# A change to a kernel

A Trainium2 kernel in raw Bass. Each change is traced through the code before it is run; then its result is given, and at the end why.

## The inputs

From the reference program:

~~~python
kernel_name = 'mk_xattn_ffn_d1_seqx_r4_fa3e8d'
~~~

The reference program's inputs, by name, type and shape:

~~~text
x: float32 [8, 256, 512]
fside_S2_0: float32 [256]
ctx_2048: float32 [8, 256, 512]
L0_xattn_k: float32 [32, 512]
L0_ffn_gate_w: float32 [8, 512]
L0_ffn_shared_wg: float32 [704, 512]
L0_ffn_shared_wu: float32 [704, 512]
L0_ffn_shared_wd: float32 [512, 704]
L0_ffn_exp_wg: float32 [8, 352, 512]
L0_ffn_exp_wu: float32 [8, 352, 512]
L0_ffn_exp_wd: float32 [8, 512, 352]
~~~

## The kernel

This version passes the check below. Parts that the changes do not touch are left out, as marked.

~~~python
from contextlib import ExitStack
import concourse.bass as bass
from concourse import mybir
ALU = mybir.AluOpType
ACT = mybir.ActivationFunctionType
AX_X = mybir.AxisListType.X
F32 = mybir.dt.float32
F16 = mybir.dt.float16
I32 = mybir.dt.int32
U32 = mybir.dt.uint32
P = 128
B, S, L = 8, 256, 512
NH = 8
H = S // NH
LB = L // P
HG = 8
G = H // HG
RG = HG * NH
TG = B * RG
Q = TG // P
T = B * S
COLS = B * NH * NH
E = 8
FF = 352
FK = -(-FF // P)
SFF = 704
SM = -(-SFF // P)
HALF = SFF % P
SH_GU = LB * 2 * SFF
SH_W = SH_GU + SM * L
SH_PIECE = 1024
SH_PIECES = -(-SH_W // SH_PIECE)
EX_W = 2 * LB * FF + FK * L
EX_PARTS = 4
EX_PIECE = EX_W // EX_PARTS
TILES = 2 * T // P + E - 1
EROWS = T + P
TROWS = E * EROWS + P
RING = 4
EPS = 1e-5
ROUTE_SCALE = 2.5
WS = 256.0
SLOTS = -(-TILES // RING) * RING
CONST_W = 4 * P + 20 + SLOTS + Q + 1
KREV = L + P
def xattn_moe(nc, x, ctx, ctx_hidden, skip, krev, gate_w, shared_w, expert_w, consts, table0, zeros, out):
    scaled = nc.dram_tensor("scaled_filters", [H, KREV], F32).ap()
# ... lines 48 to 51 left out
    pair_rows = nc.dram_tensor("pair_rows", [TROWS, L], F32).ap()
    table = nc.dram_tensor("pair_table", [TROWS, 2], I32).ap()
    with ExitStack() as stack:
        def sb(name, shape, dt):
            return stack.enter_context(nc.sbuf_tensor(name, shape, dt))
        def sem(name):
            return stack.enter_context(nc.semaphore(name))
        ps = stack.enter_context(nc.psum_tensor("banks", [P, 8, 512], F32))
        arena = sb("arena", [P, E * EX_W], F32)
        place = [0]
        def carve(words):
            place[0] += words
            return arena[:, place[0] - words:place[0]]
        kv = [carve(LB * COLS) for _ in range(2)]
        kvh = [carve(LB * COLS // 2).bitcast(F16) for _ in range(2)]
# ... lines 67 to 90 left out
        skipped = hm
        hTh = sb("hTh", [P, SM, TG], F16)
        hTl = sb("hTl", [P, SM, TG], F16)
        stages = sb("stages", [P, 2 * EX_PIECE], F32)
        stage = [stages[:, 0:EX_PIECE], stages[:, EX_PIECE:2 * EX_PIECE],
                 x_tok[1].rearrange("p q l -> p (q l)")[:, 0:EX_PIECE], mixT[:, 0:EX_PIECE]]
        early = [e * EX_W + EX_W for e in range(3)]
        def raw_piece(e, c):
            if isinstance(e, int) and 1 <= e <= 2:
                return arena[:, early[e] + c * EX_PIECE:early[e] + (c + 1) * EX_PIECE]
            return stage[c]
        kept = [stages[:, 0:Q * L].rearrange("p (q l) -> p q l", q=Q)] * 2 + [ctx_tok, normed]
        con = sb("con", [P, CONST_W], F32)
        ident, block8, before, ones = (con[:, i * P:(i + 1) * P] for i in range(4))
# ... lines 105 to 163 left out
        stage_in = [sem(f"stage_in{i}") for i in range(RING)]
        early_in = [[sem(f"early_in{e}{c}") for c in range(EX_PARTS)] for e in range(1, 3)]
        init_done = sem("init_done")
        base_stored = sem("base_stored")
# ... lines 168 to 206 left out
        hm_done = sem("hm_done")
        hh_ready = sem("hh_ready")
        hl_ready = sem("hl_ready")
        down_ready = sem("down_ready")
        base_ready = sem("base_ready")
        piece_h = sem("piece_h")
        shared_l = sem("shared_l")
        piece_l = sem("piece_l")
        gate_split_h = sem("gate_split_h")
        gate_split_l = sem("gate_split_l")
        tiles_ready = sem("tiles_ready")
        dve_step = sem("dve_step")
        pool_passed = sem("pool_passed")
        r_gu = sem("r_gu")
        r_silu = sem("r_silu")
        r_hm = sem("r_hm")
        r_xT = sem("r_xT")
        r_xh = sem("r_xh")
        r_xl = sem("r_xl")
        r_hT = sem("r_hT")
        r_hh = sem("r_hh")
        r_hl = sem("r_hl")
        r_down = sem("r_down")
        r_y = sem("r_y")
        bank = [ps[:, i, :] for i in range(8)]
        GATE, UP = bank[4], bank[5]
        def turns_of(name, g):
            if name == "prep":
                for q in range(Q):
                    yield tokT_done, Q * g + q + 1
                for q in range(Q):
                    yield skip_done, Q * g + q + 1
            elif name == "out":
                for q in range(Q):
                    yield x1_done, Q * g + q + 1
            elif name == "xf":
                for q in range(Q):
                    yield xfl_ready, Q * g + q + 1
                yield score_ready, g + 1
            elif name == "rank":
                yield rank_used, g + 1
        turn_order = [("prep", 0)]
        for g in range(G):
            turn_order += [("out", g - 1), ("xf", g - 1)] if g > 0 else []
            turn_order += [("rank", g - 1)] if 0 < g < G - 1 else []
            turn_order += [("prep", g + 1)] if g < G - 1 else []
        turn_order += [("out", G - 1), ("rank", G - 2), ("xf", G - 1), ("rank", G - 1)]
        turn_read = [t for name, g in turn_order for t in turns_of(name, g)]
        def turn_bank(name, g, k):
            n = sum(len(list(turns_of(*w))) for w in turn_order[:turn_order.index((name, g))])
            return bank[6 + (n + k) % 2]
        def backwards(v):
            return bass.AP(v.tensor, v.offset + L - 1, [v.ap[0], [-1, L]])
        def heads(v):
            return v.rearrange("p (a r) -> p a r", r=RG)
        def shared_width(i):
            return min(SH_PIECE, SH_W - i * SH_PIECE) if isinstance(i, int) else SH_PIECE
        def shared_piece(i, down, gate_up):
            down_pieces = d_n // SH_PIECE
            if isinstance(i, int) and i < down_pieces:
                return down[:, i * SH_PIECE:(i + 1) * SH_PIECE]
            return gate_up[:, bass.ds((i - down_pieces) * SH_PIECE, shared_width(i))]
        def half_tile(m):
            return isinstance(m, int) and m == 0
        def pieces_after(m):
            first = EX_PARTS * 2 + 3 * (m - 1)
            return [divmod(i, EX_PARTS) for i in range(first, min(first + 3, EX_PARTS * 5)) if m > 0]
        block = stack.enter_context(nc.Block())
        @block.sync
        def _(sp):
            def load_filter(s, par):
                sp.dma_start(filt_raw[par], filters[bass.ds(s, 1), :, :].rearrange("o p l -> (o p) l")
                             ).then_inc(filt_in[par], 16)
            def next_filter(s, par):
                sp.wait_ge(fl_ready, s - 1)
                load_filter(s, par)
            def load_rows(dst, src, done):
                for b2 in range(2):
                    sp.dma_start(dst[b2 * RG:(b2 + 1) * RG, :, :],
                                 src.rearrange("(q t) r l -> t r q l", t=2)[b2]).then_inc(done, 16)
            def load_context(g):
                sp.wait_ge(skip_done, Q * g)
                load_rows(ctx_tok, ctx_rows[g], ctx_in[g])
            def load_hidden(g):
                sp.dma_start(cT[g % 2], ctx_hidden[g]).then_inc(cT_in[g], 16)
            def store(dst, src, done):
                for b2 in range(2):
                    sp.dma_start(dst.rearrange("(q t) r l -> t r q l", t=2)[b2],
                                 src[b2 * RG:(b2 + 1) * RG, :, :]).then_inc(done, 16)
            def load_shared(i, par):
                sp.dma_start(stage[par][:, 0:SH_PIECE], shared_w[:, bass.ds(i * SH_PIECE, SH_PIECE)]
                             ).then_inc(stage_in[par], 16)
            def next_shared(i, par):
                sp.wait_ge(shared_l, i - 1)
                load_shared(i, par)
            def load_piece(e, c):
                done = early_in[e - 1][c] if isinstance(e, int) and 1 <= e <= 2 else stage_in[c]
                sp.dma_start(raw_piece(e, c), expert_w[bass.ds(e, 1), :, c * EX_PIECE:(c + 1) * EX_PIECE]
                             .rearrange("e p n -> (e p) n")).then_inc(done, 16)
            def load_expert(e):
                before = 0 if isinstance(e, int) and e == 3 else e - 1
                for c in range(EX_PARTS):
                    sp.wait_ge(piece_l, before * EX_PARTS + c + 1)
                    load_piece(e, c)
            load_rows(x_tok[0], x_rows[0], x_in[0])
            sp.dma_start(con[:], consts).then_inc(const_in, 16)
            sp.dma_start(filt_all, krev).then_inc(filt_all_in, 16)
            load_hidden(0)
            sp.dma_start(skip_col[:], skip).then_inc(small_in, 16)
            sp.dma_start(gate_raw[:], gate_w).then_inc(small_in, 16)
            load_rows(ctx_tok, ctx_rows[0], ctx_in[0])
            sp.wait_ge(filt_scaled, 1)
            sp.dma_start(scaled, filt_all).then_inc(filt_stored, 16)
            sp.wait_ge(filt_stored, 16)
            load_filter(0, 0)
            load_filter(1, 1)
            sp.wait_ge(ctx_in[0], 32)
            load_rows(x_tok[1], x_rows[1], x_in[1])
            load_shared(0, 0)
            load_shared(1, 1)
            sp.dma_start(table, table0).then_inc(init_done, 16)
            sp.dma_start(pair_rows[E * EROWS:TROWS, :], zeros).then_inc(init_done, 16)
            sp.dma_start(out[T:T + P, :], zeros).then_inc(init_done, 16)
            for g in range(G):
                s0 = g * HG
                next_filter(s0 + 2, 0)
                next_filter(s0 + 3, 1)
                if g == 0:
                    next_shared(2, 0)
                    load_hidden(1)
                elif g < G - 1:
                    if g >= 2:
                        sp.wait_ge(base_stored, 32 * (g - 1))
# ... lines 340 to 343 left out
                if g > 0:
                    if g == 1:
                        sp.wait_ge(shared_l, SH_PIECES)
                    elif g == 2:
                        sp.wait_ge(rows_sent, 16 * 2 * Q)
                    sp.wait_ge(xf_ready, Q * g)
# ... lines 350 to 354 left out
                if g == 0:
                    load_context(1)
                with sp.Fori(0, 2 if g < G - 1 else 1) as j:
                    for u in range(2):
                        next_filter(s0 + 6 + 2 * j + u, u)
# ... lines 360 to 369 left out
            sp.wait_ge(mix_done, H)
            for c in range(EX_PARTS):
                load_piece(1, c)
            sp.wait_ge(outT_ready, Q * G)
            load_piece(0, 3)
            for c in range(EX_PARTS):
                load_piece(2, c)
            load_expert(3)
            sp.wait_ge(base_ready, Q * (G - 1))
            store(out_rows[G - 2], x_tok[(G - 2) % 3], base_stored)
            with sp.Fori(4, E - 1) as e:
                load_expert(e)
            def load_tile(t, slot):
                r = sp.value_load(tile_row[0:1, bass.ds(t, 1)], min_val=0, max_val=TROWS - P)
                sp.dma_start(xg[slot], pair_rows[bass.ds(r, P), :]).then_inc(rows_in[slot], 16)
                sp.dma_start(ids[slot][:], table[bass.ds(r, P), :]).then_inc(ids_in[slot], 16)
# ... lines 386 to 393 left out
            store(out_rows[G - 1], x_tok[(G - 1) % 3], base_stored)
            with sp.Fori(0, TILES // RING - 1) as j:
                for u in range(RING):
                    sp.wait_ge(added, 16 * (j * RING + u + 1))
                    load_tile(RING + j * RING + u, u)
            for t in range(TILES // RING * RING, TILES):
                sp.wait_ge(added, 16 * (t - RING + 1))
                load_tile(t, t % RING)
            sp.wait_ge(base_stored, 32 * G)
            sp.wait_ge(init_done, 48)
            sp.wait_ge(added, 16 * TILES)
        @block.gpsimd
        def _(pool):
            def outer(s, h, g, par):
                v = heads(vT[g % 2])[:, :, bass.ds(h * NH, NH)]
                c = heads(cT[g % 2])[:, :, bass.ds(h * NH, NH)]
                shape = [P, LB * B, NH, NH]
                nc.gpsimd.tensor_tensor(kv[par].rearrange("p (a i j) -> p a i j", i=NH, j=NH),
                                        v[:, :, :, None].to_broadcast(shape), c[:, :, None, :].to_broadcast(shape),
                                        ALU.mult).then_inc(kv_ready, 1)
            def inverse_root(n):
                pool.wait_ge(var_ready, n + 1)
                nc.gpsimd.tensor_tensor(rstd[:], var_eps[:], minus_half, ALU.pow).then_inc(rstd_ready, 1)
            def place(q, k):
                return bass.IndirectOffsetOnAxis(ap=row[:, q, k:k + 1], axis=0)
            def send_rows(g):
                pool.wait_ge(pair_ready, g + 1)
                if g < G - 1:
                    pool.wait_ge(rows_kept, 16 * (g + 1))
                for q in range(Q):
                    for k in range(2):
                        nc.gpsimd.indirect_dma_start(out=pair_rows, out_offset=place(q, k), in_=kept[g][:, q, :],
                                                     in_offset=None).then_inc(rows_sent, 16)
            def send_pads():
                for e in range(E):
                    behind = bass.IndirectOffsetOnAxis(ap=pad_row[:, e:e + 1], axis=0)
                    nc.gpsimd.indirect_dma_start(out=pair_rows, out_offset=behind, in_=normed[:, 0, :],
                                                 in_offset=None).then_inc(pads_sent, 16)
            def send_pairs():
                for q in range(Q):
                    for k in range(2):
                        nc.gpsimd.indirect_dma_start(out=table, out_offset=place(q, k), in_=pair[:, q, k, :],
                                                     in_offset=None).then_inc(pairs_stored, 16)
            def filter_low(s, par):
                pool.wait_ge(fh_ready, s + 1)
                nc.gpsimd.tensor_tensor(fl[par], backwards(filt_raw[par]), fh[par], ALU.subtract).then_inc(fl_ready, 1)
            def piece(i, par):
                width = shared_width(i)
                pool.wait_ge(piece_h, i + 1)
                nc.gpsimd.tensor_tensor(shared_piece(i, d_l, gu_l), stage[par][:, 0:width], shared_piece(i, d_h, gu_h),
                                        ALU.subtract).then_inc(shared_l, 1)
# ... lines 445 to 453 left out
            for g in range(G):
                s0 = g * HG
                pool.wait_ge(kvl_ready, s0 + 1)
                outer(s0 + 2, 2, g, 0)
                inverse_root(2 * g if g > 0 else 1)
                filter_low(s0 + 2, 0)
                if g == 0:
# ... lines 461 to 464 left out
                if g == 0:
                    piece(2, 0)
                elif g >= 2:
                    send_pairs()
                with pool.Fori(0, 2) as j:
                    for u in range(2):
                        pool.wait_ge(kvl_ready, s0 + 3 + 2 * j + u)
# ... lines 472 to 484 left out
                if g == 0:
                    piece(7, 1)
                    piece(8, 0)
                    pool.wait_ge(init_done, 48)
                elif g < G - 1:
                    send_rows(g - 1)
            inverse_root(2 * G - 1)
# ... lines 492 to 496 left out
            def add_tile(t, slot):
                pool.wait_ge(r_y, t + 1)
                if not isinstance(t, int) or t > 0:
                    pool.wait_ge(added, 16 * t)
                pool.sem_inc(pool_passed, 1)
                pool.wait_ge(base_stored, 32 * G)
                nc.gpsimd.indirect_dma_start(
                    out=out, out_offset=bass.IndirectOffsetOnAxis(ap=ids[slot][:, 0:1], axis=0),
                    in_=yg[slot], in_offset=None, compute_op=ALU.add).then_inc(added, 16)
            add_tile(0, 0)
            with pool.Fori(0, (TILES - 3) // RING) as j:
                for u in range(1, RING + 1):
                    add_tile(RING * j + u, u % RING)
            for t in range(TILES - 2, TILES):
                add_tile(t, t % RING)
        @block.tensor
        def _(pe):
            turn = [0]
            def take():
                k = turn[0]
                turn[0] += 1
                if k >= 2:
                    pe.wait_ge(*turn_read[k - 2])
                return bank[6 + k % 2]
            def split_products(dst, w, x, n, first=0, end=None):
                for k in range(first, end or n):
                    (wh, wl), (xh, xl) = w(k), x(k)
                    nc.tensor.matmul(dst, wh, xh, start=(k == 0), stop=False)
                    nc.tensor.matmul(dst, wh, xl, start=False, stop=False)
                    last = nc.tensor.matmul(dst, wl, xh, start=False, stop=(k == n - 1))
                return last
            def convolve(s, par, first=False):
                pe.wait_ge(kvl_ready, s + 1)
                pe.wait_ge(fl_ready, s + 1)
                for n in range(LB):
                    if not first:
                        pe.wait_ge(prod_done, LB * s - LB + 1 + n)
                    last = split_products(
                        bank[n],
                        lambda m: (fh[par][:, (n - m) * P:(n - m + 1) * P], fl[par][:, (n - m) * P:(n - m + 1) * P]),
                        lambda m: (kvh[par][:, m * COLS:(m + 1) * COLS], kvl[par][:, m * COLS:(m + 1) * COLS]), n + 1)
                    last.then_inc(conv_ready, 1)
            def transpose_tile(dst, src, done):
                for lb in range(LB):
                    last = nc.tensor.transpose(dst[:, lb * P:(lb + 1) * P], src(lb), ident)
                last.then_inc(done, 1)
            def prepare(g):
                for q in range(Q):
                    t = take()
                    pe.wait_ge(v_ready, Q * g + q + 1)
                    transpose_tile(t, lambda lb: normed[:, q, lb * P:(lb + 1) * P], tokT_ready)
            def skip_sum(g, q):
                t = take()
                pe.wait_ge(skip_ready, Q * g + q + 1)
                nc.tensor.matmul(t, block8, skipped[:], start=True, stop=True).then_inc(skipsum_ready, 1)
            def mix_out(g):
                pe.wait_ge(mix_done, HG * (g + 1))
                for q in range(Q):
                    transpose_tile(take(), lambda lb: mixT[:, lb * TG + q * P:lb * TG + (q + 1) * P], outT_ready)
            def normed_out(g, q):
                t = take()
                pe.wait_ge(xf_ready, Q * g + q + 1)
                transpose_tile(t, lambda lb: normed[:, q, lb * P:(lb + 1) * P], xfT_ready)
            def logits(g):
                t = take()
                pe.wait_ge(xfl_ready, Q * (g + 1))
                pe.wait_ge(gate_split_l, 1)
                for q in range(Q):
                    last = split_products(
                        t[:, q * E:(q + 1) * E],
                        lambda lb: (xfh[:, lb, q * P:(q + 1) * P], xfl[:, lb, q * P:(q + 1) * P]),
                        lambda lb: (gate_h[:, lb * E:(lb + 1) * E], gate_l[:, lb * E:(lb + 1) * E]), LB)
                last.then_inc(logit_ready, 1)
            def ranks(g):
                t = take()
                pe.wait_ge(picked_ready, g + 1)
                for q in range(Q + 1):
                    for k in range(q):
                        last = nc.tensor.matmul(t[:, q * E:(q + 1) * E], ones, picked[:, k, :],
                                                start=(k == 0), stop=(k == Q - 1))
                    if q < Q:
                        nc.tensor.matmul(t[:, q * E:(q + 1) * E], before, picked[:, q, :], start=(q == 0), stop=True)
                last.then_inc(rank_ready, 1)
            def gate_up(g, m, banks=(GATE, UP), ahead=0):
                pe.wait_ge(hm_done, SM * g + m + 1 - ahead)
                if g > 0:
                    pe.wait_ge(base_ready, Q * g)
                for half, dst in enumerate(banks[0:1] if half_tile(m) else banks):
                    def weights(lb):
                        c = bass.ds(lb * 2 * SFF + half * (SFF - HALF) + m * P, P)
                        return gu_h[:, c], gu_l[:, c]
                    last = split_products(dst, weights, lambda lb: (xfh[:, lb, :], xfl[:, lb, :]), LB)
                last.then_inc(gu_ready, 1)
            def down(g, q):
                if q >= 2:
                    pe.wait_ge(base_ready, Q * g + q - 1)
                rows = [slice(0, HALF if half_tile(k) else P) for k in range(SM)]
                terms = (bank[4 + q % 2],
                         lambda k: (hTh[rows[k], k, q * P:(q + 1) * P], hTl[rows[k], k, q * P:(q + 1) * P]),
                         lambda k: (d_h[rows[k], k * L:(k + 1) * L], d_l[rows[k], k * L:(k + 1) * L]), SM)
                if q == 0:
                    pe.wait_ge(hm_done, SM * (g + 1) + (1 if g < G - 1 else 0))
                    pe.wait_ge(hl_ready, SM * (g + 1) - 1)
                    split_products(*terms, end=SM - 1)
                    pe.wait_ge(hl_ready, SM * (g + 1))
                    last = split_products(*terms, first=SM - 1)
                else:
                    last = split_products(*terms)
                last.then_inc(down_ready, 1)
            pe.wait_ge(const_in, 16)
            prepare(0)
            skip_sum(0, 0)
            skip_sum(0, 1)
            for g in range(G):
                s0 = g * HG
                convolve(s0, 0, first=(g == 0))
                if g == 1:
                    for q in range(Q):
# ... lines 615 to 620 left out
                if g > 0:
                    normed_out(g - 1, 0)
                    normed_out(g - 1, 1)
                else:
                    skip_sum(0, 2)
                    skip_sum(0, 3)
                convolve(s0 + 2, 0)
                if g > 0:
# ... lines 629 to 631 left out
                    gate_up(g - 1, 0)
                else:
                    prepare(1)
                convolve(s0 + 3, 1)
                if g > 0:
                    gate_up(g - 1, 1)
                with pe.Fori(0, 2) as j:
                    for u in range(2):
                        convolve(s0 + 4 + 2 * j + u, u)
# ... lines 641 to 664 left out
            def weights_of(t):
                return pe.value_load(tile_w[0:1, bass.ds(t, 1)], min_val=0, max_val=(E - 1) * 2 * EX_W)
            def need_of(t):
                return pe.value_load(tile_need[0:1, t:t + 1], min_val=EX_PARTS, max_val=E * EX_PARTS)
            pe.wait_ge(prod_done, LB * H)
            pairs_of_banks = ((GATE, UP), (bank[0], bank[1]))
            gate_up(G - 1, 0)
            ranks(G - 1)
            with pe.Fori(0, (SM - 2) // 2) as j:
                for u in range(2):
                    gate_up(G - 1, 1 + 2 * j + u, pairs_of_banks[(1 + u) % 2], 1)
            gate_up(G - 1, SM - 1, pairs_of_banks[(SM - 1) % 2], 1)
            def tile_in(t, slot, n):
                pe.wait_ge(rows_in[slot], 16 * n)
                transpose_tile(bank[2], lambda lb: xg[slot][:, lb * P:(lb + 1) * P], r_xT)
# ... lines 680 to 686 left out
            def tile_gate_up(t, par, w):
                pe.wait_ge(r_xl, t + 1)
                for half in range(2):
                    last = split_products(
                        bank[half][:, 0:FF],
                        lambda lb: (xgh[par][:, lb * P:(lb + 1) * P], xgl[par][:, lb * P:(lb + 1) * P]),
                        lambda lb: (experts[:, bass.ds(w + (half * LB + lb) * FF, FF)],
                                    experts[:, bass.ds(w + EX_W + (half * LB + lb) * FF, FF)]), LB)
                last.then_inc(r_gu, 1)
            def tile_hidden(t):
                pe.wait_ge(r_hm, t + 1)
                for k in range(FK):
                    c = min(k * P, FF - P)
                    last = nc.tensor.transpose(bank[3][:, k * P:(k + 1) * P], hm[:, c:c + P], ident)
                last.then_inc(r_hT, 1)
            def tile_down(t, w):
                pe.wait_ge(r_hl, t + 1)
                if not isinstance(t, int) or t > 0:
                    pe.wait_ge(r_y, t)
                last = split_products(
                    bank[4],
                    lambda k: (hgh[:, k * P:(k + 1) * P], hgl[:, k * P:(k + 1) * P]),
                    lambda k: (experts[:, bass.ds(w + 2 * LB * FF + k * L, L)],
                               experts[:, bass.ds(w + EX_W + 2 * LB * FF + k * L, L)]), FK)
                last.then_inc(r_down, 1)
# ... lines 712 to 715 left out
            for t in range(1, RING + 1):
# ... lines 717 to 723 left out
                tile_hidden(t)
            pe.wait_ge(piece_l, E * EX_PARTS)
            with pe.Fori(1, (TILES - 3) // RING) as j:
                for u in range(1, RING + 1):
                    t = RING * j + u
# ... lines 729 to 731 left out
                    tile_hidden(t)
            for t in range(TILES - 2, TILES):
                tile_gate_up(t, t % 2, weights_of(t))
                if t + 1 < TILES:
                    tile_in(t + 1, (t + 1) % RING, (t + 1) // RING + 1)
                tile_down(t - 1, weights_of(t - 1))
                tile_hidden(t)
            tile_down(TILES - 1, weights_of(TILES - 1))
        @block.scalar
        def _(act):
            def high_parts(s, par, n, reuse=True):
                act.wait_ge(filt_in[par], 16 * n)
                if reuse:
                    act.wait_ge(conv_ready, LB * s - LB)
                nc.scalar.activation(fh[par], backwards(filt_raw[par]), ACT.Copy).then_inc(fh_ready, 1)
                act.wait_ge(kv_ready, s + 1)
                nc.scalar.activation(kvh[par], kv[par], ACT.Copy).then_inc(kvh_ready, 1)
            def layer_norm(src, done):
                for q in range(Q):
                    nc.scalar.activation(normed[:, q, :], src[:, q, :], ACT.Identity, bias=shift[:, q:q + 1],
                                         scale=rstd[:, q:q + 1]).then_inc(done, 1)
            def values(g):
                act.wait_ge(v_shift_ready, g + 1)
                if g == 1:
                    act.wait_ge(skip_ready, Q)
                if g >= 2:
                    act.wait_ge(rows_kept, 16 * (g - 1))
                    act.wait_ge(xfT_ready, Q * (g - 1))
                layer_norm(x_tok[g % 3], v_ready)
            def turned(g):
                if g >= 2:
                    act.wait_ge(mix_done, HG * (g - 1))
                for q in range(Q):
                    act.wait_ge(tokT_ready, Q * g + q + 1)
                    nc.scalar.copy(vT[g % 2].rearrange("p (a t) -> p a t", a=LB)[:, :, q * P:(q + 1) * P],
                                   turn_bank("prep", g, q).rearrange("p (a t) -> p a t", a=LB)
                                   ).then_inc(tokT_done, 1)
            def feed_norm(g):
                act.wait_ge(shift_ready, g + 1)
                layer_norm(x_tok[g % 3], xf_ready)
            def normed_high(g, tiles=range(Q)):
                if g > 0:
                    act.wait_ge(gu_ready, SM * g)
                for q in tiles:
                    act.wait_ge(xfT_ready, Q * g + q + 1)
                    nc.scalar.copy(xfh[:, :, q * P:(q + 1) * P],
                                   turn_bank("xf", g, q).rearrange("p (a t) -> p a t", a=LB)).then_inc(xfh_ready, 1)
            def scores(g):
                act.wait_ge(logit_ready, g + 1)
                nc.scalar.activation(score[:], turn_bank("xf", g, Q)[:, 0:Q * E].rearrange("p (q e) -> p q e", e=E),
                                     ACT.Sigmoid, scale=1 / WS).then_inc(score_ready, 1)
            def gated(g, m, gate=GATE):
                act.wait_ge(gu_ready, SM * g + m + 1)
                p = slice(0, HALF if half_tile(m) else P)
                nc.scalar.activation(silu[p, :], gate[p, :], ACT.Silu, scale=1 / WS).then_inc(silu_ready, 1)
                act.wait_ge(hm_done, SM * g + m + 2)
                if g > 0:
                    act.wait_ge(down_ready, Q * g)
                nc.scalar.copy(hTh[p, bass.ds(m, 1), :].rearrange("p o t -> p (o t)"), hm[p, :]).then_inc(hh_ready, 1)
            def expert(e, *parts):
                for c in parts or range(EX_PARTS):
                    high = experts[:, e * (2 * EX_W) + c * EX_PIECE:e * (2 * EX_W) + (c + 1) * EX_PIECE]
                    if 2 <= e <= 3 and c == 0:
                        act.wait_ge(piece_l, EX_PARTS * e)
                    if e == 4 and c == 0:
                        act.wait_ge(rows_sent, 16 * 2 * Q * (G - 1))
                    if 1 <= e <= 2:
                        act.wait_ge(early_in[e - 1][c], 16)
                    else:
                        shared = len(range(c, SH_PIECES, 2)) if c < 2 else 0
                        act.wait_ge(stage_in[c], 16 * (shared + max(e - 1, 1)))
                    nc.scalar.activation(high, raw_piece(e, c), ACT.Copy, scale=WS).then_inc(piece_h, 1)
            def shared(i, par, n):
                act.wait_ge(stage_in[par], 16 * n)
                raw = stage[par][:, 0:shared_width(i)]
                nc.scalar.activation(shared_piece(i, d_h, gu_h), raw, ACT.Copy, scale=WS)
                nc.scalar.activation(raw, raw, ACT.Copy, scale=WS).then_inc(piece_h, 1)
            act.wait_ge(filt_all_in, 16)
            nc.scalar.activation(filt_all, filt_all, ACT.Copy, scale=WS).then_inc(filt_scaled, 1)
            act.wait_ge(small_in, 32)
            nc.scalar.activation(gate_h[:], gate_raw[:], ACT.Copy, scale=WS).then_inc(gate_split_h, 1)
            values(0)
            turned(0)
            high_parts(0, 0, 1, reuse=False)
            for g in range(G):
                s0 = g * HG
                high_parts(s0 + 1, 1, s0 // 2 + 1, reuse=(g > 0))
                if g == 0:
                    shared(0, 0, 1)
                high_parts(s0 + 2, 0, s0 // 2 + 2)
                if g == 0:
                    shared(1, 1, 1)
                else:
                    feed_norm(g - 1)
                    normed_high(g - 1, range(0, 2))
                high_parts(s0 + 3, 1, s0 // 2 + 2)
                if g == 0:
                    values(1)
                    turned(1)
                    shared(2, 0, 2)
                else:
                    normed_high(g - 1, range(2, Q))
                    scores(g - 1)
                    gated(g - 1, 0)
                with act.Fori(0, 2) as j:
                    for u in range(2):
                        if g == 0:
                            shared(3 + 2 * j + u, (1 + u) % 2, j + 2 + u)
                        high_parts(s0 + 4 + 2 * j + u, u, s0 // 2 + 3 + j)
                        if g > 0:
                            gated(g - 1, 1 + 2 * j + u)
                if g > 0:
                    gated(g - 1, SM - 1)
                if g < G - 1:
                    if g > 0:
                        values(g + 1)
                        turned(g + 1)
                    high_parts(s0 + HG, 0, s0 // 2 + HG // 2 + 1)
                if g == 0:
                    shared(7, 1, 4)
                    shared(8, 0, 5)
            act.wait_ge(mix_done, H)
            expert(0, 0, 1, 2)
            feed_norm(G - 1)
            normed_high(G - 1)
            expert(0, 3)
            expert(1, 0, 1)
            scores(G - 1)
            expert(1, 2, 3)
            gates = (GATE, bank[0])
            for m in range(SM):
                gated(G - 1, m, gates[m % 2])
                for e, c in pieces_after(m):
                    expert(e, c)
            def tile_high(t, par):
                act.wait_ge(r_xT, t + 1)
                nc.scalar.copy(xgh[par], bank[2]).then_inc(r_xh, 1)
            act.wait_ge(base_stored, 32 * (G - 1))
            for e in range(E - 3, E):
                if e == E - 2:
                    tile_high(0, 0)
                elif e == E - 1:
                    act.wait_ge(down_ready, Q * G)
                expert(e)
            def tile_silu(t):
                act.wait_ge(r_gu, t + 1)
                nc.scalar.activation(silu[:, 0:FF], bank[0][:, 0:FF], ACT.Silu, scale=1 / WS).then_inc(r_silu, 1)
            def tile_out(t, slot, n):
                act.wait_ge(ids_in[slot], 16 * n)
                act.wait_ge(r_down, t + 1)
                if not isinstance(t, int) or t >= RING:
                    act.wait_ge(added, 16 * (t - RING + 1))
                nc.scalar.activation(yg[slot], bank[4], ACT.Copy, scale=ids[slot][:, 1:2].bitcast(F32)
                                     ).then_inc(r_y, 1)
            def tile_hidden_high(t):
                act.wait_ge(r_hT, t + 1)
                nc.scalar.copy(hgh, bank[3][:, 0:FK * P]).then_inc(r_hh, 1)
            tile_silu(0)
            tile_high(1, 1)
            tile_hidden_high(0)
            for t in range(1, RING + 1):
                tile_silu(t)
                tile_high(t + 1, (t + 1) % 2)
                if t == 1:
                    act.wait_ge(base_stored, 32 * G)
                tile_out(t - 1, (t - 1) % RING, (t - 1) // RING + 1)
                tile_hidden_high(t)
            with act.Fori(1, (TILES - 3) // RING) as j:
                for u in range(1, RING + 1):
                    t = RING * j + u
                    tile_silu(t)
                    tile_high(t + 1, (u + 1) % 2)
                    tile_out(t - 1, u - 1, j + 1)
                    tile_hidden_high(t)
            for t in range(TILES - 2, TILES):
                tile_silu(t)
                if t + 1 < TILES:
                    tile_high(t + 1, (t + 1) % 2)
                tile_out(t - 1, (t - 1) % RING, (t - 1) // RING + 1)
                tile_hidden_high(t)
            tile_out(TILES - 1, (TILES - 1) % RING, (TILES - 1) // RING + 1)
        @block.vector
        def _(dve):
            steps = [0]
            def link(*ins):
                for i in ins:
                    i.then_inc(dve_step, 1)
                    steps[0] += 1
                dve.wait_ge(dve_step, steps[0])
            def low_parts(s, par):
                dve.wait_ge(kvh_ready, s + 1)
                nc.vector.tensor_tensor(kvl[par], kv[par], kvh[par], ALU.subtract).then_inc(kvl_ready, 1)
            def finish(s, h, g):
                products(s, h, g)
                total(s, h)
            def products(s, h, g):
                if not isinstance(s, int) or s > 0:
                    dve.wait_ge(mix_done, s)
                for n in range(LB):
                    dve.wait_ge(conv_ready, LB * s + n + 1)
                    c = heads(cT[g % 2])[:, n * B:(n + 1) * B, bass.ds(h * NH, NH)]
                    nc.vector.tensor_tensor(
                        prod[:, n * COLS:(n + 1) * COLS].rearrange("p (b i j) -> p b i j", i=NH, j=NH),
                        bank[n].rearrange("p (b i j) -> p b i j", i=NH, j=NH),
                        c[:, :, :, None].to_broadcast([P, B, NH, NH]), ALU.mult).then_inc(prod_done, 1)
            def total(s, h):
                dve.wait_ge(prod_done, LB * s + LB)
                nc.vector.tensor_reduce(heads(mixT)[:, :, bass.ds(h * NH, NH)],
                                        prod.rearrange("p (a i j) -> p a j i", i=NH, j=NH), AX_X, ALU.add
                                        ).then_inc(mix_done, 1)
            def moments(src):
                link(*[nc.vector.bn_stats(stats[:, q, :], src[:, q, :]) for q in range(Q)])
                link(*[nc.vector.bn_aggr(meanvar[:, q, :], stats[:, q, :]) for q in range(Q)])
                nc.vector.tensor_scalar(var_eps[:], meanvar[:, :, 1], EPS, None, ALU.add).then_inc(var_ready, 1)
            def shift_by(done):
                nc.vector.scalar_tensor_tensor(out=shift[:], in0=meanvar[:, :, 0], scalar=-1.0, in1=rstd[:],
                                               op0=ALU.mult, op1=ALU.mult).then_inc(done, 1)
            def value_moments(g):
                dve.wait_ge(x_in[g], 32)
                moments(x_tok[g % 3])
            def values(g):
                dve.wait_ge(rstd_ready, (0 if g == 0 else 2 * g - 1) + 1)
                shift_by(v_shift_ready)
            def skip_product(g, q):
                if q > 0:
                    dve.wait_ge(skipsum_ready, Q * g + q)
                dve.wait_ge(v_ready, Q * g + q + 1)
                dve.wait_ge(ctx_in[g], 32)
                nc.vector.scalar_tensor_tensor(out=skipped[:], in0=ctx_tok[:, q, :], scalar=skip_col[:, g:g + 1],
                                               in1=normed[:, q, :], op0=ALU.mult, op1=ALU.mult).then_inc(skip_ready, 1)
            def skip_term(g, q):
                dve.wait_ge(skipsum_ready, Q * g + q + 1)
                if q + 1 < Q:
                    skip_product(g, q + 1)
                c, r = ctx_tok[:, q, :], x_tok[g % 3][:, q, :]
                t = nc.vector.tensor_tensor(c, turn_bank("prep", g, 2 * Q + q), c, ALU.mult)
                link(t)
                nc.vector.tensor_tensor(r, r, c, ALU.add).then_inc(skip_done, 1)
            def normed_low(g, tiles=range(Q)):
                for q in tiles:
                    dve.wait_ge(xfh_ready, Q * g + q + 1)
                    c = slice(q * P, (q + 1) * P)
                    nc.vector.tensor_tensor(xfl[:, :, c], turn_bank("xf", g, q).rearrange("p (a t) -> p a t", a=LB),
                                            xfh[:, :, c], ALU.subtract).then_inc(xfl_ready, 1)
# ... lines 976 to 1012 left out
            def tile_table():
# ... lines 1014 to 1027 left out
                link(nc.vector.tensor_tensor(t_row[:], t_row[:], t_start, ALU.subtract),
                     nc.vector.tensor_scalar(tile_w[:], t_exp[:], float(E - 1), float(2 * EX_W), ALU.min, ALU.mult))
                link(nc.vector.tensor_scalar(t_exp[:], t_exp[:], float(E - 1), None, ALU.min))
                link(nc.vector.tensor_scalar(tile_need[:], t_exp[:], float(EX_PARTS), float(EX_PARTS), ALU.mult, ALU.add))
                nc.vector.tensor_scalar(tile_row[:], t_row[:], float(E * EROWS // P), float(P), ALU.min, ALU.mult
                                        ).then_inc(tiles_ready, 1)
            def gated(g, m, up=UP):
                dve.wait_ge(silu_ready, SM * g + m + 1)
                if not isinstance(m, int) or SM * g + m > 0:
                    dve.wait_ge(hl_ready, SM * g + m)
                p = slice(0, HALF if half_tile(m) else P)
                if half_tile(m):
                    up = GATE[HALF:2 * HALF, :]
                nc.vector.scalar_tensor_tensor(out=hm[p, :], in0=up, scalar=1 / WS, in1=silu[p, :], op0=ALU.mult,
                                               op1=ALU.mult).then_inc(hm_done, 1)
                dve.wait_ge(hh_ready, SM * g + m + 1)
                one = "p o t -> p (o t)"
                nc.vector.tensor_tensor(hTl[p, bass.ds(m, 1), :].rearrange(one), hm[p, :],
                                        hTh[p, bass.ds(m, 1), :].rearrange(one), ALU.subtract).then_inc(hl_ready, 1)
            def add_shared(g, q):
                dve.wait_ge(down_ready, Q * g + q + 1)
                r = x_tok[g % 3][:, q, :]
                nc.vector.scalar_tensor_tensor(out=r, in0=bank[4 + q % 2], scalar=1 / WS, in1=r, op0=ALU.mult,
                                               op1=ALU.add).then_inc(base_ready, 1)
            def mixed(g):
                for q in range(Q):
                    dve.wait_ge(outT_ready, Q * g + q + 1)
                    r = x_tok[g % 3][:, q, :]
                    nc.vector.scalar_tensor_tensor(out=r, in0=turn_bank("out", g, q), scalar=1 / WS, in1=r,
                                                   op0=ALU.mult, op1=ALU.add).then_inc(x1_done, 1)
                dve.wait_ge(x1_done, Q * (g + 1))
                moments(x_tok[g % 3])
            def mixed_shift(g):
                dve.wait_ge(rstd_ready, (2 * g + 2 if g < G - 1 else 2 * G - 1) + 1)
                shift_by(shift_ready)
            def expert_piece(e, c):
                at = e * (2 * EX_W) + c * EX_PIECE
                dve.wait_ge(piece_h, SH_PIECES + e * EX_PARTS + c + 1)
                nc.vector.scalar_tensor_tensor(
                    out=experts[:, bass.ds(at + EX_W, EX_PIECE)], in0=raw_piece(e, c), scalar=WS,
                    in1=experts[:, bass.ds(at, EX_PIECE)], op0=ALU.mult, op1=ALU.subtract).then_inc(piece_l, 1)
            def expert(e, *parts):
                for c in parts or range(EX_PARTS):
                    expert_piece(e, c)
            value_moments(0)
# ... lines 1073 to 1083 left out
            for g in range(G):
# ... lines 1085 to 1087 left out
                if g == 0:
                    total(s0, 0)
                else:
                    if g == 1:
                        skip_term(1, 2)
# ... lines 1093 to 1101 left out
                if g == 0:
                    skip_term(0, 2)
                    skip_term(0, 3)
                    values(1)
                else:
                    low_parts(s0 + 3, 1)
                    normed_low(g - 1, range(2, Q))
                if g == 0:
                    low_parts(s0 + 3, 1)
                finish(s0 + 2, 2, g)
                if g > 0:
                    pick(g - 1)
                    gated(g - 1, 0)
                with dve.Fori(0, 2) as j:
                    for u in range(2):
                        h = 4 + 2 * j + u
                        low_parts(s0 + h, u)
                        finish(s0 + h - 1, h - 1, g)
                        if g > 0:
                            gated(g - 1, 1 + 2 * j + u)
                if g == 0:
                    low_parts(s0 + HG, 0)
                finish(s0 + HG - 1, HG - 1, g)
                if g == 0:
                    skip_product(1, 0)
                    skip_term(1, 0)
                    skip_term(1, 1)
                else:
                    gated(g - 1, SM - 1)
                    if g < G - 1:
                        pairs(g - 1)
                        value_moments(g + 1)
                        values(g + 1)
                if 0 < g < G - 1:
                    add_shared(g - 1, 0)
                    add_shared(g - 1, 1)
                    skip_product(g + 1, 0)
                    skip_term(g + 1, 0)
                    add_shared(g - 1, 2)
                    skip_term(g + 1, 1)
                    skip_term(g + 1, 2)
                    low_parts(s0 + HG, 0)
                    add_shared(g - 1, 3)
                    skip_term(g + 1, 3)
            mixed(G - 1)
            add_shared(G - 2, 0)
            mixed_shift(G - 1)
            add_shared(G - 2, 1)
            pairs(G - 2)
            expert(0, 0, 1)
            add_shared(G - 2, 2)
            expert(0, 2)
            normed_low(G - 1, range(0, 2))
            add_shared(G - 2, 3)
            normed_low(G - 1, range(2, Q))
            expert(0, 3)
            expert(1, 0, 1)
            pick(G - 1)
            expert(1, 2, 3)
            ups = (UP, bank[1])
            for m in range(SM):
                gated(G - 1, m, ups[m % 2])
                if m == 0:
                    pairs(G - 1)
                for e, c in pieces_after(m):
                    expert_piece(e, c)
                if m == 3:
                    tile_table()
            def tile_low(t, par):
                dve.wait_ge(r_xh, t + 1)
                nc.vector.tensor_tensor(xgl[par], bank[2], xgh[par], ALU.subtract).then_inc(r_xl, 1)
            for e in range(E - 3, E):
                if e == E - 2:
                    tile_low(0, 0)
                expert(e)
                if e < E - 1:
                    add_shared(G - 1, 2 * (e - E + 3))
                    add_shared(G - 1, 2 * (e - E + 3) + 1)
            def tile_gated(t):
                dve.wait_ge(r_silu, t + 1)
                nc.vector.scalar_tensor_tensor(out=hm[:, 0:FF], in0=bank[1][:, 0:FF], scalar=1 / WS,
                                               in1=silu[:, 0:FF], op0=ALU.mult, op1=ALU.mult).then_inc(r_hm, 1)
            def tile_hidden_low(t):
                dve.wait_ge(r_hh, t + 1)
                nc.vector.tensor_tensor(hgl, bank[3][:, 0:FK * P], hgh, ALU.subtract).then_inc(r_hl, 1)
            tile_gated(0)
            tile_low(1, 1)
            tile_hidden_low(0)
            with dve.Fori(0, (TILES - 3) // 2) as j:
                for u in range(1, 3):
                    t = 2 * j + u
                    tile_gated(t)
                    tile_low(t + 1, (u + 1) % 2)
                    tile_hidden_low(t)
            for t in range(TILES - 2, TILES):
                tile_gated(t)
                if t + 1 < TILES:
                    tile_low(t + 1, (t + 1) % 2)
                tile_hidden_low(t)
def constants():
    import numpy as np
    con = np.zeros((P, CONST_W), np.float32)
    p = np.arange(P)
    con[:, 0:P] = np.eye(P)
    con[:, P:2 * P] = p[:, None] // NH == p[None, :] // NH
    con[:, 2 * P:3 * P] = p[:, None] < p[None, :]
    con[:, 3 * P:4 * P] = 1
    c = 4 * P
    con[:, c:c + 8] = np.arange(8)
    con[:, c + 8:c + 12] = -0.5
    con[:, c + 12:c + 20] = np.arange(E) * EROWS
    con[:, c + 20:c + 20 + SLOTS] = np.arange(SLOTS)
    con[:, -1] = p
    con[:, c + 20 + SLOTS:-1] = (np.arange(Q)[None] * 2 + p[:, None] // RG) * S + p[:, None] % RG
    table = np.zeros((TROWS, 2), np.int32)
    table[:, 0] = T + np.arange(TROWS) % P
    return con, table, np.zeros((P, L), np.float32)
def kernel(x, fside_S2_0, ctx_2048, L0_xattn_k, L0_ffn_gate_w, L0_ffn_shared_wg, L0_ffn_shared_wu, L0_ffn_shared_wd,
           L0_ffn_exp_wg, L0_ffn_exp_wu, L0_ffn_exp_wd):
    import numpy as np
    import concourse.bacc as bacc
    from concourse.bass_utils import run_bass_kernel_spmd
    def rows(w, n):
        w = w.reshape(*w.shape[:-2], n, P, w.shape[-1])
        w = np.moveaxis(w, -3, -2)
        return w.reshape(*w.shape[:-2], n * w.shape[-1])
    def padded(w, n):
        return np.concatenate([w, np.zeros((*w.shape[:-1], n - w.shape[-1]), w.dtype)], -1)
    a = {k: np.asarray(v) for k, v in dict(
        x=x, skip=fside_S2_0, ctx=ctx_2048, k=L0_xattn_k, gate=L0_ffn_gate_w, sg=L0_ffn_shared_wg, su=L0_ffn_shared_wu,
        sd=L0_ffn_shared_wd, eg=L0_ffn_exp_wg, eu=L0_ffn_exp_wu, ed=L0_ffn_exp_wd).items()}
    con, table, zeros = constants()
    gate, up, whole = a["sg"].T, a["su"].T, SFF - HALF
    gu = np.concatenate([gate[:, whole:], up[:, whole:], gate[:, 0:whole], up[:, 0:whole]], -1)
    sd = np.concatenate([padded(a["sd"][:, whole:], P), a["sd"][:, 0:whole]], -1).T
    ed = a["ed"]
    whole = (FK - 1) * P
    last = np.concatenate([np.zeros((E, L, FK * P - FF), ed.dtype), ed[:, :, whole:]], -1)
    ed = np.concatenate([ed[:, :, 0:whole], last], -1)
    t = lambda w: np.swapaxes(w, -1, -2)
    arrays = {
        "x": a["x"], "ctx": a["ctx"],
        "ctx_hidden": a["ctx"].reshape(B, G, RG, LB, P).transpose(1, 4, 3, 0, 2).reshape(G, P, LB * TG),
        "skip": np.tile(a["skip"].reshape(G, RG).T, (2, 1)),
        "krev": padded(a["k"][:, ::-1], KREV),
        "gate_w": rows(a["gate"].T, LB),
        "shared_w": padded(np.concatenate([rows(sd, SM), rows(gu, LB)], -1), SH_PIECES * SH_PIECE),
        "expert_w": np.concatenate([rows(t(a["eg"]), LB), rows(t(a["eu"]), LB), rows(t(ed), FK)], -1),
        "consts": con, "table0": table, "zeros": zeros,
    }
    arrays = {f"in_{k}": np.ascontiguousarray(v) for k, v in arrays.items()}
    nc = bacc.Bacc("TRN2", target_bir_lowering=False, num_devices=1)
    args = [nc.dram_tensor(k, v.shape, mybir.dt.from_np(v.dtype), kind="ExternalInput").ap() for k, v in arrays.items()]
    out = nc.dram_tensor("out", (T + P, L), F32, kind="ExternalOutput").ap()
    xattn_moe(nc, *args, out)
    r = run_bass_kernel_spmd(nc, [arrays], core_ids=[0])
    return r.results[0]["out"][0:T].reshape(B, S, L)
~~~

## The check

Each version is built for the chip and then run in the instruction-level simulator with its race detector on. The run must end, and the outputs must be finite and agree with the reference within bounds. A version can fail by a data race, a semaphore race, a deadlock, NaN or inf, wrong values, a read of memory that it has not written, or a refusal by the build. The simulator fills memory that was never written with NaN and refuses most reads of bytes that still belong to an earlier tile.

## Change 1, to the kernel above

~~~diff
--- before.py
+++ after.py
@@ -269,8 +269,8 @@
         def half_tile(m):
             return isinstance(m, int) and m == 0
         def pieces_after(m):
-            first = EX_PARTS * 2 + 3 * (m - 1)
-            return [divmod(i, EX_PARTS) for i in range(first, min(first + 3, EX_PARTS * 5)) if m > 0]
+            first = EX_PARTS * 2 + 2 * (m - 1)
+            return [divmod(i, EX_PARTS) for i in range(first, first + 2 if m < SM - 1 else EX_PARTS * 5) if m > 0]
         block = stack.enter_context(nc.Block())
         @block.sync
         def _(sp):
@@ -867,12 +867,9 @@
                 act.wait_ge(r_xT, t + 1)
                 nc.scalar.copy(xgh[par], bank[2]).then_inc(r_xh, 1)
             act.wait_ge(base_stored, 32 * (G - 1))
-            for e in range(E - 3, E):
-                if e == E - 2:
-                    tile_high(0, 0)
-                elif e == E - 1:
-                    act.wait_ge(down_ready, Q * G)
-                expert(e)
+            expert(E - 3)
+            tile_high(0, 0)
+            expert(E - 2)
             def tile_silu(t):
                 act.wait_ge(r_gu, t + 1)
                 nc.scalar.activation(silu[:, 0:FF], bank[0][:, 0:FF], ACT.Silu, scale=1 / WS).then_inc(r_silu, 1)
@@ -889,6 +886,7 @@
             tile_silu(0)
             tile_high(1, 1)
             tile_hidden_high(0)
+            act.wait_ge(down_ready, Q * G)
             for t in range(1, RING + 1):
                 tile_silu(t)
                 tile_high(t + 1, (t + 1) % 2)
@@ -896,6 +894,7 @@
                     act.wait_ge(base_stored, 32 * G)
                 tile_out(t - 1, (t - 1) % RING, (t - 1) // RING + 1)
                 tile_hidden_high(t)
+                expert(E - 1, t - 1)
             with act.Fori(1, (TILES - 3) // RING) as j:
                 for u in range(1, RING + 1):
                     t = RING * j + u
@@ -1170,13 +1169,13 @@
             def tile_low(t, par):
                 dve.wait_ge(r_xh, t + 1)
                 nc.vector.tensor_tensor(xgl[par], bank[2], xgh[par], ALU.subtract).then_inc(r_xl, 1)
-            for e in range(E - 3, E):
-                if e == E - 2:
-                    tile_low(0, 0)
-                expert(e)
-                if e < E - 1:
-                    add_shared(G - 1, 2 * (e - E + 3))
-                    add_shared(G - 1, 2 * (e - E + 3) + 1)
+            expert(E - 3)
+            add_shared(G - 1, 0)
+            add_shared(G - 1, 1)
+            tile_low(0, 0)
+            expert(E - 2)
+            add_shared(G - 1, 2)
+            add_shared(G - 1, 3)
             def tile_gated(t):
                 dve.wait_ge(r_silu, t + 1)
                 nc.vector.scalar_tensor_tensor(out=hm[:, 0:FF], in0=bank[1][:, 0:FF], scalar=1 / WS,
@@ -1187,7 +1186,12 @@
             tile_gated(0)
             tile_low(1, 1)
             tile_hidden_low(0)
-            with dve.Fori(0, (TILES - 3) // 2) as j:
+            for t in range(1, EX_PARTS + 1):
+                tile_gated(t)
+                tile_low(t + 1, (t + 1) % 2)
+                tile_hidden_low(t)
+                expert(E - 1, t - 1)
+            with dve.Fori(EX_PARTS // 2, (TILES - 3) // 2) as j:
                 for u in range(1, 3):
                     t = 2 * j + u
                     tile_gated(t)
~~~

### Trace

1. Hunks, in order.
 - `pieces_after`: two pieces per m instead of three, the rest at m = SM-1. Touches the order of `stage`/`experts` work and `piece_h`, `piece_l`.
 - Scalar tail: the loop over experts 5..7 becomes expert(5), tile_high(0,0), expert(6).
 - Scalar: `act.wait_ge(down_ready, Q * G)` moves behind tile_hidden_high(0).
 - Scalar: `expert(E - 1, t - 1)` is appended to tiles 1..4.
 - Vector tail: the loop is unrolled without expert(7).
 - Vector: tiles 1..4 are peeled, each ending in one piece of expert 7, and the Fori starts at EX_PARTS // 2.

2. Constants. H = 32, G = 4, Q = 4, SM = 6, FK = 3, SH_PIECES = 9, EX_W = 4352, EX_PIECE = 1088, TILES = 39.

3. `pieces_after` by hand. m=0 gives nothing, by `if m > 0`. m=1 gives 8,9; m=2 10,11; m=3 12,13; m=4 14,15; m=5 range(16,20). That is pieces 8..19 once each, in order. The conditional is the second argument of `range`, so it parses as intended. Both engines use the same function. At every m the cumulative count is at most the old one, so writes into the arena move later relative to the remaining gate_up work, never earlier.

4. Can the later pieces block? Expert 3, c=0 at m=3 waits `piece_l` 12; the Vector engine finished pieces 8..11 by m=2. Expert 2, c=0 at m=1 waits 8, reached by expert 1. Expert 4 at m=5 needs its stage loads, which the sync engine issues after `piece_l` 13..16, reached at m=3 and m=4. `rows_sent` 96·G-independent check: the wait is 16·2·4·3 = 384, from send_rows(0..2). send_rows(2) needs `pairs(G - 2)`, which Vector issues before expert(0). pairs is partly left out, but its call position is unchanged. Nothing blocks here.

5. `expert(E - 1, t - 1)` with t=1: parts is the tuple (0,), which is truthy, so `parts or range(EX_PARTS)` yields only c=0. t=4 gives c=3. All four pieces occur once.

6. Counts for expert 7. Vector waits `piece_h` at 9 + 28 + c + 1 = 38..41. Scalar is the only incrementer and its order is shared 0..8, then experts 0..7. Vector's `piece_l` runs 29..32 in that same order. `stage_in[0]` for e=7 waits 16·(5+6) = 176, the same formula as before. No wait can be met by a different increment.

7. Who loads expert 7? `sp.Fori(4, E - 1)` covers 4..6; the load of 7 must be in lines 386 to 393, which are left out. With the load_expert form it waits `piece_l` 25..28, reached by expert(6), before tile 0's gated on Vector. Whether these lines hold another wait is not shown.

8. Vector tiles: peeled 1..4, then j=2,u=1 gives t=5; j=17,u=2 gives 36; then 37 and 38. Buffer parity (t+1)%2 equals (u+1)%2 in the loop. Scalar still runs 1..4, then 5..36, then 37 and 38. Every tile is visited once.

9. Deadlock around `pe.wait_ge(piece_l, E * EX_PARTS)`? This comes after Tensor's tiles 1..4. Value 32 needs Vector's expert(7,3), after tile_hidden_low(4), which needs `r_hh` 5, then `r_hT` 5 from tile_hidden(4), issued before that wait. Scalar's expert(7,3) comes after tile_hidden_high(4). In its iteration 4 Scalar needs tile_high(5), that is tile_in(5) from Tensor; the final loop prints the pattern gate_up(t), tile_in(t+1), tile_down(t-1), tile_hidden(t). Lines 717 to 723 are left out but end in that tile_hidden(t). tile_in(5) needs `added` 32, from tile_out(1) at t=2. It is available.

10. Can an early tile need expert 7 itself? `need_of` reaches 32 for expert 7, and Vector would then wait on Tensor while Tensor waits on Vector. tile_table is partly left out; by the row layout tiles go by expert in order. Each token sends its two pairs to two picks, so if these are distinct experts, expert 7 takes at most T = 2048 of 4096 pairs. Experts 0..6 then hold at least 2048 pairs, hence at least 16 tiles. Tiles 0..4 need at most 28, complete before tile_gated(0). This closes for any routing with distinct picks.

11. Vector's order expert(5), add_shared 0,1, tile_low(0), expert(6), add_shared 2,3 equals the old expansion. Scalar's tile_high(0,0) also keeps its place between experts 5 and 6.

12. The moved down_ready wait. It protects the d_h and d_l that shared down reads against expert 7's writes; it still precedes expert(7,0) on Scalar. Vector's low write follows `piece_h` 38, so it is covered too.
 What now runs before it: tile_silu(0), tile_high(1,1), tile_hidden_high(0). If hgh lay over hTh: `r_hT` 1 needs `r_hm` 1, which Vector issues after add_shared(G-1,3), itself behind `down_ready` 16. tile_silu(0) needs tile 0's gate_up, whose function is defined after lines 680 to 686, so the call falls in lines 712 to 715; whether all downs precede is not shown, but silu is not a down operand. xgh's aliasing is left out. No printed line makes a race.

13. Stage lifetime. Expert 7's raw data now stays in stages, x_tok[1] and mixT until tile 4. Does a tile access overwrite them? x_tok[1] last held group 1, since group 3 uses x_tok[0]. Shown tile writers are xg, ids, yg, xgh, xgl, hgh, hgl, silu and hm; their carving is in left-out lines. An alias on a stage would be a fault, but no printed line shows one.

14. PSUM and weights. expert pieces touch SBUF only, so no bank is added. Tensor reads of `experts` in tiles 1..4 use weight offsets of experts at most 6 (step 10); expert 7 occupies f16 columns from 7·8704 = 60928, disjoint. After tile 4 the wait on 32 orders them.

15. New neighbours. On Scalar, tile_hidden_high(4) and expert(7,3) share no operand by name; on Vector the high part comes through `piece_h`, a semaphore. The Trainium skill's VectorE page warns that queue order alone does not secure a same-engine read after write; no such read is added, since hgl goes to Tensor via `r_hl`.

16. Weighing. The riskiest new access is expert 7's late write and its stage reads during tiles 1..4; `act.wait_ge(down_ready, Q * G)`, the `piece_h` and `piece_l` counts and Tensor's wait on 32 close the printed part. The residue is an alias or wait in left-out lines. The forecast is a pass.

Verdict before the run: it passes the check (chance of passing: 79 in 100).

### Result

The version passed the check.

## Why change 1 passed

A near version deadlocked:

~~~text
DeadlockException: Deadlock detected!
simulate(): machine quiescent with 62 timeline(s) still parked — deadlock:
  core 0 I-1184: parked on SemWait { wait: SyncWait { sync_type: semaphore, id: 201, ant_name: Some("r_y"), wait_mode: sem_ge_imm, wait_value: Some(1), wait_reg: None }, receive_overhead_ns: 8 }
  core 0 I-4295: parked on SemWait { wait: SyncWait { sync_type: semaphore, id: 182, ant_name: Some("base_ready"), wait_mode: sem_ge_imm, wait_value: Some(13), wait_reg: None }, receive_overhead_ns: 29 }
~~~

From that version to this one:

~~~diff
--- before.py
+++ after.py
@@ -271,5 +271,5 @@
         def pieces_after(m):
             first = EX_PARTS * 2 + 2 * (m - 1)
-            return [divmod(i, EX_PARTS) for i in range(first, min(first + 2, EX_PARTS * 5)) if m > 0]
+            return [divmod(i, EX_PARTS) for i in range(first, first + 2 if m < SM - 1 else EX_PARTS * 5) if m > 0]
         block = stack.enter_context(nc.Block())
         @block.sync
~~~

The shortened schedule could most easily have broken in its total. `pieces_after` must still hand out pieces 8..19, because later waits count absolutely. At two per m, m=1..4 cover 8..15. The condition `first + 2 if m < SM - 1 else EX_PARTS * 5` makes m=5 cover 16..19, so `piece_h` and `piece_l` both reach 20 expert pieces before expert 5.

The near version's `min(first + 2, EX_PARTS * 5)` gives only 16 and 17 at m=5, leaving `piece_h` at 9+18=27 and `piece_l` at 18. Counting on by the printed code: Scalar's first two pieces of expert 5 raise `piece_h` to 29. Vector's first waits for 9+20+1=30. Scalar's third waits for `stage_in[2]` at 64, whose load Sync holds on `piece_l` 19. The three wait on each other.

The message prints two of 62 parked waits, and they fit as likely consequences. `base_ready` 13 is the wait of `down(G - 1, 2)`, fed by `add_shared(G - 1, 0)`, which Vector issues after expert 5. `r_y` 1 is `add_tile(0, 0)`. The cycle itself is not in the printed message. The rule, that absolute counts need every piece issued, comes from the code.

On a chip. No chip run of this version is shown, and a pass in the simulator leaves that open.

The trace in hindsight. The forecast was right. Step 3 decided it: m=5 gives 16..19, so all twelve pieces come once; step 6 carries the counts on to `piece_h` 38..41. Step 16 names expert 7's late write as riskiest, while the near version broke at the total that step 3 had closed. Steps 7, 9, 12 and 13 rest partly on left-out lines; step 10 assumes distinct picks, and step 13 guesses what the `base_stored` wait protects. The pass settles the alias and load doubts for the simulator on the check's inputs only.

To carry over. When a change alters how many pieces each trip issues, add up all trips and confirm the total that later absolute semaphore waits assume, the last trip included.
